# A change to a kernel

A Trainium2 kernel in Tile. Each change is traced through the code before it is run; then its result is given, and at the end why.

## The inputs

The reference program's inputs, by name, type and shape:

~~~text
x: float32 [1, 384, 384, 128]
L0_conv_norm_g: float32 [128]
L0_conv_norm_b: float32 [128]
L0_conv_Wl: float32 [128, 128]
L0_conv_bl: float32 [128]
L0_conv_Wlg: float32 [128, 128]
L0_conv_blg: float32 [128]
L0_conv_Wr: float32 [128, 128]
L0_conv_br: float32 [128]
L0_conv_Wrg: float32 [128, 128]
L0_conv_brg: float32 [128]
L0_conv_onorm_g: float32 [128]
L0_conv_onorm_b: float32 [128]
L0_conv_Wout: float32 [128, 128]
L0_conv_bout: float32 [128]
L0_conv_Wg: float32 [128, 128]
L0_conv_bg: float32 [128]
L1_conv_W_left: float32 [128, 128]
L1_conv_b_left: float32 [128]
L1_conv_W_right: float32 [128, 128]
L1_conv_b_right: float32 [128]
L1_conv_W_gate: float32 [128, 128]
L1_conv_b_gate: float32 [128]
L1_conv_W_eq: float32 [128, 128]
L1_conv_b_eq: float32 [128]
L1_conv_W_out: float32 [128, 128]
L1_conv_b_out: float32 [128]
L1_conv_ln_scale: float32 [128]
L1_conv_ln_bias: float32 [128]
~~~

## The kernel

This version passes the check below.

~~~python
from contextlib import ExitStack
import concourse.bass as bass
import concourse.tile as tile
from concourse import mybir
from concourse.masks import make_identity
from concourse._compat import with_exitstack
F32 = mybir.dt.float32
AF = mybir.ActivationFunctionType
ALU = mybir.AluOpType
PSUM = bass.MemoryType.PSUM
DRAM = bass.MemoryType.DRAM
P = 128
EPS = 1e-5
@with_exitstack
def triangle_then_gated_row_kernel(ctx: ExitStack, tc: tile.TileContext, a: dict, out: bass.AP):
    nc = tc.nc
    x = a["x"].rearrange("b i j c -> (b i) j c")
    y = out.rearrange("b i j c -> (b i) j c")
    N, _, C = x.shape
    H = a["L0_conv_Wl"].shape[1]
    assert C == P and H == P and N % P == 0
    NB = N // P
    G = 64
    NG = N // G
    XR = 8
    KEEP = 2
    RG = 4
    A = 9
    L = 4
    TR = 16
    cpool = ctx.enter_context(tc.tile_pool(name="const", bufs=1))
    dpool = ctx.enter_context(tc.tile_pool(name="scratch", bufs=1, space=DRAM))
    lr_d = dpool.tile([H, N, N, 2], F32, name="lr_d")
    core_d = dpool.tile([N, H, N], F32, name="core_d")
    rstd_d = dpool.tile([N, N], F32, name="rstd_d")
    xt_d = dpool.tile([C, N, NB, P], F32, name="xt_d")
    nd_d = dpool.tile([N, N], F32, name="nd_d")
    def seq(ins):
        return tc.keep_in_program_order(ins)
    def const(shape, name):
        return cpool.tile(shape, F32, tag=name, name=name)
    def load(dst, src, queue=nc.sync):
        seq(queue.dma_start(out=dst, in_=src))
    def column(name, queue=nc.sync):
        t = const([P, 1], "col_" + name)
        load(t, a[name].rearrange("(p o) -> p o", o=1), queue)
        return t
    def matrix(name):
        t = const([P, P], "mat_" + name)
        load(t, a[name])
        return t
    chunks = [(kb, ig, c) for kb in range(NB) for ig in range(NG) for c in range(G // XR)]
    kept = {(NB - 1, ig): None for ig in range(NG - KEEP, NG)}
    end2 = ctx.enter_context(ExitStack())
    with ExitStack() as ctx2:
        lrp = ctx2.enter_context(tc.tile_pool(name="lr", bufs=2))
        inp = [ctx2.enter_context(tc.tile_pool(name="p2in", bufs=2))]
        loaded2 = {}
        def load_h(h):
            if h < H:
                t = inp[h % 3 // 2].tile([P, NB, N, 2], F32, tag="lrh", name="lrh")
                src = lr_d[h].rearrange("(b p) i s -> p b (i s)", p=P)
                i1 = 2 * G * (NG - KEEP)
                dst = t.rearrange("p b i s -> p b (i s)")
                seq(nc.sync.dma_start(out=dst[:, :NB - 1], in_=src[:, :NB - 1]))
                seq(nc.sync.dma_start(out=dst[:, NB - 1, :i1], in_=src[:, NB - 1, :i1]))
                loaded2[h] = t
        with tc.tile_pool(name="p1x", bufs=6, side="right") as xp, \
             tc.tile_pool(name="p1w", bufs=6, side="right") as wp, \
             tc.tile_pool(name="p1s", bufs=5, side="right") as sp, \
             tc.tile_pool(name="p1z", bufs=6, side="right") as ztp, \
             tc.tile_pool(name="p1d", bufs=2, side="right") as dp, \
             tc.tile_pool(name="p1t", bufs=2, space=PSUM) as tps, \
             tc.tile_pool(name="p1p", bufs=3, space=PSUM) as pps:
            NQ = XR // 4
            AHEAD = NQ + 4
            HS = H // 8
            loaded, normed = {}, {}
            lr, full = {}, []
            def load_chunk(n, queue=nc.sync):
                if n < len(chunks):
                    kb, ig, c = chunks[n]
                    i0 = ig * G + c * XR
                    xt = xp.tile([P, XR, C], F32, tag="xt", name="xt")
                    seq(queue.dma_start(
                        out=xt, in_=x[i0:i0 + XR, kb * P:(kb + 1) * P, :].rearrange("i k c -> k i c")
                    ))
                    loaded[n] = xt
            for n in range(2):
                load_chunk(n)
            stage = lrp.tile([P, H, G, 2], F32, tag="lr", name="stage").rearrange("p h i s -> p (h i s)")
            wst, bst = stage[:, 0:4 * H], stage[:, 4 * H:8 * H]
            m1, d = stage[:, 8 * H:9 * H], stage[:, 9 * H:9 * H + 1]
            sides = ("l", "r", "lg", "rg")
            for n, w in enumerate(sides):
                load(wst[:, n * H:(n + 1) * H], a["L0_conv_W" + w], nc.scalar)
            g0, b0 = column("L0_conv_norm_g", nc.scalar), column("L0_conv_norm_b", nc.scalar)
            for n, b in enumerate(sides):
                load(bst[:, n * H:(n + 1) * H], a["L0_conv_b" + b].partition_broadcast(P), nc.scalar)
            for n in range(2, 6):
                load_chunk(n, nc.scalar)
            ident = const([P, P], "ident")
            make_identity(nc, ident)
            avg = const([P, P], "avg")
            seq(nc.vector.memset(avg, 1.0 / P))
            mhalf = const([P, 16], "mhalf")
            seq(nc.vector.memset(mhalf, -0.5))
            warm = const([P, 1], "warm")
            seq(nc.scalar.activation(warm, mhalf[:, 0:1], AF.Sigmoid))
            wz = const([P, 4 * H], "wz")
            p1 = pps.tile([P, 2, 4 * H], F32, tag="pr", name="p1")[:, 0]
            def fold():
                seq(nc.vector.tensor_sub(d, b0, g0))
                seq(nc.vector.tensor_scalar(m1, avg, d, None, ALU.mult))
                seq(nc.tensor.matmul(p1, lhsT=m1, rhs=wst, start=True, stop=True))
                seq(nc.vector.tensor_scalar(bst, bst, 1.0 / C, None, ALU.mult))
                seq(nc.vector.scalar_tensor_tensor(wst, wst, g0, bst, ALU.mult, ALU.add))
            def weights():
                for g in range(2):
                    gs = slice(g * 2 * H, (g + 1) * 2 * H)
                    seq(nc.vector.tensor_add(
                        wz[:, gs].rearrange("p (h s) -> p s h", s=2),
                        wst[:, gs].rearrange("p (s h) -> p s h", s=2),
                        p1[:, gs].rearrange("p (s h) -> p s h", s=2),
                    ))
            wc = const([P, C], "wc")
            bz = const([P, 1], "bz")
            later = []
            def after(kind, name):
                shape, view = ([P, 1], "(p o) -> p o") if kind == "col" else ([P, P], None)
                t = const(shape, kind + "_" + name)
                later.append((t, a[name].rearrange(view, o=1) if view else a[name]))
                return t
            go, bo = after("col", "L0_conv_onorm_g"), after("col", "L0_conv_onorm_b")
            wout0, bout0 = after("mat", "L0_conv_Wout"), after("col", "L0_conv_bout")
            wg0, bg0 = after("mat", "L0_conv_Wg"), after("col", "L0_conv_bg")
            wleft, bleft = after("mat", "L1_conv_W_left"), after("col", "L1_conv_b_left")
            weq, beq = after("mat", "L1_conv_W_eq"), after("col", "L1_conv_b_eq")
            wright, bright = after("mat", "L1_conv_W_right"), after("col", "L1_conv_b_right")
            wgate, bgate = after("mat", "L1_conv_W_gate"), after("col", "L1_conv_b_gate")
            wout1, bout1 = after("mat", "L1_conv_W_out"), after("col", "L1_conv_b_out")
            lns, lnb = const([P, C], "lns"), const([P, C], "lnb")
            later.append((lns, a["L1_conv_ln_scale"].partition_broadcast(P)))
            later.append((lnb, a["L1_conv_ln_bias"].partition_broadcast(P)))
            def late_weights():
                m2 = wp.tile([P, 4, C], F32, tag="z", name="m2", bufs=2)[:, 0]
                seq(nc.vector.tensor_scalar(m2, avg, go, -1.0, ALU.mult, ALU.mult))
                seq(nc.vector.tensor_add(wleft, wleft, weq))
                seq(nc.vector.tensor_add(bleft, bleft, beq))
                seq(nc.vector.tensor_scalar(lns, lns, -1.0, None, ALU.mult))
                return m2
            def late_products(m2):
                ps = tps.tile([P, 4, P], F32, tag="pt", name="pw")
                own = ((wleft, bleft), (wgate, bgate), (wright, bright))
                seq(nc.tensor.matmul(ps[:, 0], lhsT=m2, rhs=wout0, start=True, stop=True))
                seq(nc.tensor.matmul(ps[:, 1, 0:1], lhsT=wout0, rhs=bo, start=True, stop=True))
                for n, (w, b) in enumerate(own):
                    seq(nc.tensor.matmul(ps[:, 2, n:n + 1], lhsT=w, rhs=bout1, start=True, stop=True))
                seq(nc.vector.scalar_tensor_tensor(wc, wout0, go, ps[:, 0], ALU.mult, ALU.add))
                seq(nc.vector.tensor_add(bz, ps[:, 1, 0:1], bout0))
                for n, (w, b) in enumerate(own):
                    seq(nc.vector.tensor_sub(b, b, ps[:, 2, n:n + 1]))
                seq(nc.vector.tensor_scalar(bright, bright, float(N), None, ALU.mult))
            def stats(n, q, half):
                if q == 0 and half == 0:
                    normed[n] = [sp.tile(s, F32, tag=t, name=t) for t, s in
                                 (("st", [P, XR, 6]), ("mv", [P, XR, 2]), ("rs", [P, XR]), ("sd", [P, XR]))]
                st, mv, _, _ = normed[n]
                r0 = 4 * q + 2 * half
                for r in range(r0, r0 + 2):
                    seq(nc.vector.bn_stats(st[:, r, :], loaded[n][:, r, :]))
                for r in range(r0, r0 + 2):
                    seq(nc.vector.bn_aggr(mv[:, r, :], st[:, r, :]))
            def powers(n, q):
                if n == 0 or q == NQ - 1:
                    lo, hi = (4 * q if n == 0 else 0), 4 * q + 4
                    _, mv, rs, sd = normed[n]
                    mv, rs, sd = mv[:, lo:hi], rs[:, lo:hi], sd[:, lo:hi]
                    kb, ig, c = chunks[n]
                    if c == 0 and lo == 0:
                        nds[kb, ig] = dp.tile([P, G], F32, tag="nd", name="nd")
                    nd = nds[kb, ig][:, c * XR + lo:c * XR + hi]
                    seq(nc.gpsimd.tensor_scalar(sd, mv[:, :, 1], EPS, 1.0, ALU.add, ALU.mult))
                    seq(nc.gpsimd.tensor_tensor(rs, sd, mhalf[:, :hi - lo], ALU.pow))
                    seq(nc.gpsimd.tensor_tensor(sd, sd, rs, ALU.mult))
                    seq(nc.gpsimd.tensor_tensor(nd, mv[:, :, 0], sd, ALU.subtract))
            def shift(n, q):
                kb, ig, c = chunks[n]
                z = wp.tile([P, 4, C], F32, tag="z", name="z", bufs=2)
                nd = nds[kb, ig][:, c * XR + 4 * q:c * XR + 4 * q + 4]
                seq(nc.gpsimd.tensor_tensor(
                    z, loaded[n][:, 4 * q:4 * q + 4, :], nd.unsqueeze(2).to_broadcast([P, 4, C]), ALU.subtract
                ))
                return z
            def front(n, q, z):
                pt = tps.tile([P, 4, P], F32, tag="pt", name="pt")
                for r in range(4):
                    seq(nc.tensor.transpose(pt[:, r, :], z[:, r, :], ident))
                zt = zts[n, q] = ztp.tile([P, 4, P], F32, tag="zt", name="zt")
                seq(nc.scalar.copy(zt, pt))
            def store_zt(n, q):
                kb, ig, c = chunks[n]
                i0 = ig * G + c * XR + 4 * q
                seq(nc.sync.dma_start(out=xt_d[:, i0:i0 + 4, kb, :], in_=zts.pop((n, q))))
            def store_nd(kb, ig):
                pt = tps.tile([P, 4, P], F32, tag="pt", name="pt")
                seq(nc.tensor.transpose(pt[:G, 0], nds.pop((kb, ig)), ident))
                ndt = dp.tile([G, P], F32, tag="ndt", name="ndt")
                seq(nc.scalar.copy(ndt, pt[:G, 0]))
                seq(nc.sync.dma_start(out=nd_d[ig * G:(ig + 1) * G, kb * P:(kb + 1) * P], in_=ndt))
            def store_slice():
                if full:
                    kb, ig, hs, t = full.pop(0)
                    seq(nc.sync.dma_start(
                        out=lr_d[hs:hs + HS, kb * P:(kb + 1) * P, ig * G:(ig + 1) * G, :].rearrange(
                            "h k i s -> k h (i s)"),
                        in_=t[:, hs:hs + HS].rearrange("k h i s -> k h (i s)"),
                    ))
            def back(n, q, half):
                kb, ig, c = chunks[n]
                if c == 0 and q == 0 and half == 0:
                    lr[kb, ig] = lrp.tile([P, H, G, 2], F32, tag="lr", name="lr")
                t = lr[kb, ig]
                pr = pps.tile([P, 2, 4 * H], F32, tag="pr", name="pr")
                for r in range(2):
                    seq(nc.tensor.matmul(
                        pr[:, r, :], lhsT=zts[n, q][:, 2 * half + r, :], rhs=wz, start=True, stop=True
                    ))
                r0 = 4 * q + 2 * half
                rs = [normed[n][2][:, r:r + 1] for r in range(r0, r0 + 2)]
                sg = [wp.tile([P, 2 * H], F32, tag="sg", name="sg") for _ in range(2)]
                for r in range(2):
                    seq(nc.scalar.activation(sg[r], pr[:, r, 2 * H:], AF.Sigmoid, scale=rs[r]))
                for r in range(2):
                    seq(nc.vector.scalar_tensor_tensor(
                        t[:, :, c * XR + r0 + r, :],
                        pr[:, r, :2 * H].rearrange("k (h s) -> k h s", s=2),
                        rs[r],
                        sg[r].rearrange("k (h s) -> k h s", s=2),
                        ALU.mult, ALU.mult,
                    ))
                if c == G // XR - 1 and q == NQ - 1 and half == 1:
                    if (kb, ig) in kept:
                        kept[kb, ig] = t
                    else:
                        full.extend((kb, ig, hs, t) for hs in range(0, H, HS))
            steps = [(n, q) for n in range(len(chunks)) for q in range(NQ)]
            zs = {}
            nds, zts = {}, {}
            for k in range(AHEAD):
                for half in range(2):
                    stats(*steps[k], half)
                if k < AHEAD - 1:
                    powers(*steps[k])
                if k == 0:
                    fold()
                    zs[0] = shift(*steps[0])
                    front(*steps[0], zs.pop(0))
                if k == 1:
                    weights()
                    zs[1] = shift(*steps[1])
            for k, (n, q) in enumerate(steps):
                if k + 2 < len(steps):
                    zs[k + 2] = shift(*steps[k + 2])
                if k + AHEAD - 1 < len(steps):
                    powers(*steps[k + AHEAD - 1])
                for half in range(2):
                    back(n, q, half)
                    if half == 0 and k + 1 < len(steps):
                        front(*steps[k + 1], zs.pop(k + 1))
                    if k + AHEAD < len(steps):
                        stats(*steps[k + AHEAD], half)
                if q == NQ - 1:
                    del loaded[n], normed[n]
                    load_chunk(n + 6)
                    if chunks[n][2] == G // XR - 1:
                        store_nd(*chunks[n][:2])
                store_zt(n, q)
                store_slice()
                if k == 4:
                    for t, src in later:
                        load(t, src)
                if k == 20:
                    m2 = late_weights()
                if k == 21:
                    late_products(m2)
                if k == len(steps) - 2 * G // 4 + 16:
                    assert not full
                    for h in range(2):
                        load_h(h)
        spool, rp = (end2.enter_context(tc.tile_pool(name=n, bufs=b, side="right", reuse_waits="tile"))
                     for n, b in (("stats", 1), ("rstd", 2)))
        roots = {}
        def variance(b, s):
            if b not in roots:
                roots[b] = [rp.tile([P, N], F32, tag=n, name=n, bufs=c) for n, c in (("ve", NB), ("r", NB), ("m", 2))]
            ve, _, m = (w[:, s] for w in roots[b])
            seq(nc.vector.scalar_tensor_tensor(m, csum[:, b, s], 1.0 / (H * H), csum[:, b, s], ALU.mult, ALU.mult))
            seq(nc.vector.scalar_tensor_tensor(ve, csq[:, b, s], 1.0 / H, m, ALU.mult, ALU.subtract))
            seq(nc.vector.tensor_scalar(ve, ve, 0.0, EPS, ALU.max, ALU.add))
        def root(b, s=None):
            ve, r, _ = roots[b]
            seq(nc.scalar.activation(r, ve, AF.Sqrt))
        def inverse(b, s):
            _, r, m = (w[:, s] for w in roots[b])
            seq(nc.vector.reciprocal(m, r))
        def newton(b, s):
            ve, r, m = (w[:, s] for w in roots[b])
            seq(nc.vector.tensor_mul(r, m, m))
            seq(nc.vector.scalar_tensor_tensor(r, r, -0.5, ve, ALU.mult, ALU.mult))
            seq(nc.vector.scalar_tensor_tensor(r, r, 1.5, m, ALU.add, ALU.mult))
        with tc.tile_pool(name="p2r", bufs=2, side="right", reuse_waits="tile") as rrp, \
             tc.tile_pool(name="p2more", bufs=1, side="right", reuse_waits="tile") as more, \
             tc.tile_pool(name="p2out", bufs=2, side="right", reuse_waits="tile") as op, \
             tc.tile_pool(name="p2sq", bufs=1, side="right", reuse_waits="tile") as qp, \
             tc.tile_pool(name="p2ps", bufs=2, space=PSUM, reuse_waits="tile") as ps, \
             tc.tile_pool(name="p2one", bufs=1, space=PSUM, reuse_waits="tile") as ps1:
            csum = spool.tile([P, NB, N], F32, name="csum")
            csq = spool.tile([P, NB, N], F32, name="csq")
            seq(nc.vector.memset(csum, 0.0))
            seq(nc.vector.memset(csq, 0.0))
            inp.append(more)
            load_h(2)
            right = {}
            def fill(h):
                if h < H:
                    t = loaded2[h]
                    rr = right[h] = rrp.tile([P, NB, N], F32, tag="rr", name="rr")
                    i1 = G * (NG - KEEP)
                    seq(nc.gpsimd.tensor_copy(rr[:, :NB - 1], t[:, :NB - 1, :, 1]))
                    seq(nc.gpsimd.tensor_copy(rr[:, NB - 1, :i1], t[:, NB - 1, :i1, 1]))
                    for (kb, ig), lrt in kept.items():
                        i = slice(ig * G, (ig + 1) * G)
                        seq(nc.gpsimd.tensor_copy(t[:, kb, i, 0], lrt[:, h, :, 0]))
                        seq(nc.gpsimd.tensor_copy(rr[:, kb, i], lrt[:, h, :, 1]))
            fill(0)
            for h in range(H):
                fill(h + 1)
                t, rr = loaded2.pop(h), right.pop(h)
                pc = ps.tile([P, NB, 512], F32, tag="pc", name="pc")
                banks = [pc[:, ib, :N] for ib in range(NB)]
                order = [(kb, ib) for kb in range(NB) for ib in range(NB)]
                if h == H - 1:
                    banks[0] = ps1.tile([P, 512], F32, name="pc0")[:, :N]
                    order.sort(key=lambda o: o[1] > 0)
                    seq(nc.scalar.activation(warm, mhalf[:, 0:1], AF.Sqrt, scale=-1.0))
                for kb, ib in order:
                    seq(nc.tensor.matmul(
                        banks[ib], lhsT=t[:, kb, ib * P:(ib + 1) * P, 0], rhs=rr[:, kb],
                        start=(kb == 0), stop=(kb == NB - 1),
                    ))
                ct = op.tile([P, NB, N], F32, tag="ct", name="ct")
                sq = qp.tile([P, NB, N], F32, tag="sq", name="sq")
                to = core_d[:, h, :].rearrange("(b p) j -> p b j", p=P)
                if h < H - 1:
                    seq(nc.scalar.copy(ct, pc[:, :, :N]))
                    seq(nc.scalar.activation(sq, ct, AF.Square))
                    seq(nc.vector.tensor_add(csum, csum, ct))
                    seq(nc.vector.tensor_add(csq, csq, sq))
                    load_h(h + 3)
                    queue = nc.sync if h < H - 3 else nc.scalar
                    seq(queue.dma_start(out=to, in_=ct))
                else:
                    seq(nc.scalar.copy(ct[:, 0], banks[0]))
                    seq(nc.scalar.activation(sq[:, 0], ct[:, 0], AF.Square))
                    seq(nc.scalar.dma_start(out=to[:, 0], in_=ct[:, 0]))
                    seq(nc.vector.tensor_add(csum[:, 0], csum[:, 0], ct[:, 0]))
                    seq(nc.vector.tensor_add(csq[:, 0], csq[:, 0], sq[:, 0]))
                    variance(0, slice(0, N))
                    root(0)
                    inverse(0, slice(0, N))
                    newton(0, slice(0, N))
                    seq(nc.scalar.copy(ct[:, 1:], pc[:, 1:, :N]))
                    seq(nc.scalar.dma_start(out=to[:, 1:], in_=ct[:, 1:]))
                    seq(nc.gpsimd.tensor_tensor(sq[:, 1:], ct[:, 1:], ct[:, 1:], ALU.mult))
                    seq(nc.gpsimd.tensor_tensor(csum[:, 1:], csum[:, 1:], ct[:, 1:], ALU.add))
                    seq(nc.gpsimd.tensor_tensor(csq[:, 1:], csq[:, 1:], sq[:, 1:], ALU.add))
    with ExitStack() as ctx3:
        def pool(name, bufs, **kw):
            return ctx3.enter_context(tc.tile_pool(name=name, bufs=bufs, reuse_waits="tile", **kw))
        xp, fp, inp, op = pool("p3x", 6), pool("p3f", A + 4), pool("p3in", 3), pool("p3out", 3)
        wp, sp = pool("p3w", 4), pool("p3s", 4)
        lp = pool("p3l", 11)
        ps, ps2 = pool("p3ps", 4, space=PSUM), pool("p3ps2", 4, space=PSUM)
        def bank(name):
            return ps.tile([P, 512], F32, tag="bank", name=name)
        def work(name, pool=wp):
            return pool.tile([P, N], F32, tag=name, name=name)
        cols = [slice(b * P, (b + 1) * P) for b in range(NB)]
        lnsb = lns.unsqueeze(1).to_broadcast([P, NB, C])
        lnbb = lnb.unsqueeze(1).to_broadcast([P, NB, C])
        rows, yts, pair, quad, xin, xts, cin = {}, {}, {}, {}, {}, {}, {}
        def load_x(i0):
            if i0 < TR:
                xt = xin[i0] = xp.tile([P, RG, N], F32, tag="xt", name="xn")
                seq(nc.sync.dma_start(
                    out=xt.rearrange("p i (b c) -> p i b c", b=NB),
                    in_=x[i0:i0 + RG].rearrange("i (b p) c -> p i b c", p=P),
                ))
            elif i0 < N:
                xt = xts[i0] = xp.tile([P, RG, N], F32, tag="xt", name="xt")
                seq(nc.sync.dma_start(
                    out=xt.rearrange("p i j -> p (i j)"),
                    in_=nd_d[i0:i0 + RG].rearrange("i j -> (i j)").partition_broadcast(P),
                ))
        def add_x(i0):
            if TR <= i0 < N:
                seq(nc.gpsimd.dma_start(
                    out=xts[i0].rearrange("p i j -> p (i j)"),
                    in_=xt_d[:, i0:i0 + RG].rearrange("c i b k -> c (i b k)"), accum_op=ALU.add,
                ))
        def load_core(i0):
            if i0 < N:
                ct = inp.tile([P, RG, N], F32, tag="ct", name="ct")
                seq(nc.sync.dma_start(out=ct, in_=core_d[i0:i0 + RG].rearrange("i h j -> h i j")))
                rt = None
                if i0 > 0:
                    rt = inp.tile([P, RG, N], F32, tag="rt", name="rt")
                    seq(nc.sync.dma_start(
                        out=rt.rearrange("p i j -> p (i j)"),
                        in_=rstd_d[i0:i0 + RG].rearrange("i j -> (i j)").partition_broadcast(P),
                    ))
                cin[i0] = ct, rt
        firsts = list(range(0, N - 48, 8)) + list(range(N - 48, N, 4))
        group, sums, turn = {}, {}, []
        for i0, i1 in zip(firsts, firsts[1:] + [N]):
            sums[i1 + 2] = i0, i1
            for i in range(i0, i1):
                group[i] = i0, i - i0
                t = turn[-1] + 1 if i else 0
                turn.append(max(i1 + 3, t - (i0 >= N - 48 and i % 8 == 1 and t > i + 7)))
        assert turn[N - 5:] == list(range(N + 2, N + 7))
        at = {t: [i for i in range(N) if turn[i] == t] for t in range(N + 7)}
        def store_rstd(b):
            seq(nc.sync.dma_start(out=rstd_d[b * P:(b + 1) * P, :], in_=roots[b][1]))
        def front(f):
            r = rows.get(f - L)
            if r:
                pg = bank("pg")
                seq(nc.tensor.matmul(pg[:, :N], lhsT=wg0, rhs=r["xT"], start=True, stop=True))
                gT = r["gT"] = work("gT", fp)
                seq(nc.scalar.activation(gT, pg[:, :N], AF.Sigmoid, bias=bg0))
            if f < N:
                i0, n = f // RG * RG, f % RG
                if f >= TR:
                    xT = xts[i0][:, n]
                else:
                    xT = work("xT", fp)
                    pxt = ps2.tile([P, 512], F32, tag="py", name="pxt") if f < A else bank("pxt")
                    for s in cols:
                        seq(nc.tensor.transpose(pxt[:, s], xin[i0][:, n, s], ident))
                    if 4 <= f < A:
                        seq(nc.vector.tensor_copy(xT, pxt[:, :N]))
                    else:
                        seq(nc.scalar.copy(xT, pxt[:, :N]))
                rows[f] = {"xT": xT}
        def right_sums(i0, i1):
            q = quad[i0]
            pq = bank("pq")
            seq(nc.tensor.matmul(pq[:, :i1 - i0], lhsT=wright, rhs=q["tot"][:, :i1 - i0], start=True, stop=True))
            q["rsum"] = sp.tile([P, 8], F32, tag="rsum", name="rsum")
            seq(nc.vector.tensor_scalar(q["rsum"][:, :i1 - i0], pq[:, :i1 - i0], bright, None, ALU.add))
        def scale_core(i):
            ct, rt = cin[i // RG * RG]
            cs = rows[i]["cs"] = work("cs")
            if rt is None:
                pb = bank("pb")
                one = ident[:, i:i + 1].to_broadcast([P, P])
                seq(nc.tensor.matmul(pb[:, :N], lhsT=one, rhs=roots[0][1], start=True, stop=True))
                seq(nc.vector.tensor_mul(cs, ct[:, i % RG], pb[:, :N]))
            else:
                seq(nc.gpsimd.tensor_tensor(cs, ct[:, i % RG], rt[:, i % RG], ALU.mult))
        def layer0(i):
            r = rows[i]
            m, n = group[i]
            if n == 0:
                quad[m] = {"tot": sp.tile([P, 8], F32, tag="tot", name="tot")}
            pr = bank("pr")
            seq(nc.tensor.matmul(pr[:, :N], lhsT=wc, rhs=r["cs"], start=True, stop=True))
            seq(nc.vector.scalar_tensor_tensor(pr[:, :N], pr[:, :N], bz, r["gT"], ALU.add, ALU.mult))
            x1T = r["x1T"] = work("x1T", lp)
            seq(nc.vector.scalar_tensor_tensor(
                x1T, pr[:, :N], bout1, r["xT"], ALU.add, ALU.add, accum_out=quad[m]["tot"][:, n:n + 1]
            ))
        def out_matrix(i):
            wo = rows[i]["wo"] = wp.tile([P, C], F32, tag="wo", name="wo")
            m, n = group[i]
            seq(nc.scalar.activation(wo, wout1, AF.Copy, scale=quad[m]["rsum"][:, n:n + 1]))
        def gated_left(i):
            r = rows[i]
            pg2, pl = bank("pg2"), bank("pl")
            seq(nc.tensor.matmul(pg2[:, :N], lhsT=wgate, rhs=r["x1T"], start=True, stop=True))
            seq(nc.tensor.matmul(pl[:, :N], lhsT=wleft, rhs=r["x1T"], start=True, stop=True))
            g2 = work("g2")
            seq(nc.scalar.activation(g2, pg2[:, :N], AF.Sigmoid, bias=bgate))
            u = r["u"] = work("u", lp)
            seq(nc.vector.scalar_tensor_tensor(u, pl[:, :N], bleft, g2, ALU.add, ALU.mult))
        def layer1(i, py):
            r = rows[i]
            r["py"] = py
            for s in cols:
                seq(nc.tensor.matmul(py[:, s], lhsT=r["u"][:, s], rhs=r["wo"], start=True, stop=False))
                seq(nc.tensor.matmul(
                    py[:, s], lhsT=r["x1T"][:, s], rhs=ident, start=False, stop=True, is_transpose=True
                ))
        def stats1(i):
            py = rows[i]["py"]
            m, n = divmod(i, 2)
            if n == 0:
                pair[m] = [sp.tile(s, F32, tag=k, name=k) for k, s in
                           (("mv", [P, 2, NB, 2]), ("rs", [P, 2, NB]), ("nm", [P, 2, NB]))]
            mv, rs, nm = pair[m]
            st = sp.tile([P, NB, 6], F32, tag="st", name="st")
            for b in range(NB):
                seq(nc.vector.bn_stats(st[:, b, :], py[:, cols[b]]))
            for b in range(NB):
                seq(nc.vector.bn_aggr(mv[:, n, b, :], st[:, b, :]))
            if n == 1:
                seq(nc.gpsimd.tensor_scalar(rs, mv[:, :, :, 1], EPS, 1.0, ALU.add, ALU.mult))
                seq(nc.gpsimd.tensor_tensor(
                    rs, rs, mhalf[:, :2 * NB].rearrange("p (a b) -> p a b", b=NB), ALU.pow
                ))
                seq(nc.gpsimd.tensor_tensor(nm, mv[:, :, :, 0], rs, ALU.mult))
                seq(nc.gpsimd.tensor_scalar(rs, rs, -1.0, 0.0, ALU.mult, ALU.add))
        def norm1(i):
            m, n = divmod(i, 2)
            mv, rs, nm = pair[m]
            py = rows[i]["py"]
            for b, s in enumerate(cols):
                seq(nc.scalar.activation(
                    py[:, s], py[:, s], AF.Identity, bias=nm[:, n, b:b + 1], scale=rs[:, n, b:b + 1]
                ))
        def last(i):
            i0, n = i // RG * RG, i % RG
            if n == 0:
                yts[i] = op.tile([P, RG, NB, C], F32, tag="yt", name="yt")
            yt = yts[i0][:, n]
            py = rows.pop(i)["py"]
            seq(nc.vector.tensor_tensor(yt, py[:, :N].rearrange("p (b c) -> p b c", b=NB), lnsb, ALU.mult))
            seq(nc.gpsimd.tensor_tensor(yt, yt, lnbb, ALU.add))
        def store(i0):
            seq(nc.sync.dma_start(out=y[i0:i0 + RG].rearrange("i (b p) c -> p i b c", p=P), in_=yts.pop(i0)))
        for i0 in range(0, 4 * RG, RG):
            load_x(i0)
        load_core(0)
        store_rstd(0)
        load_core(RG)
        pieces = [(variance, b, s) for b in range(1, NB) for s in cols]
        pieces += [(root, b, None) for b in range(1, NB)]
        pieces += [(step, b, s) for b in range(1, NB) for step in (inverse, newton) for s in cols]
        f, fetched, added = 0, TR, TR
        for t in range(N + 3):
            while f < min(N + L, t + max(L, A - t // 3)):
                front(f)
                f += 1
            if t % RG == 0:
                load_core(t + 2 * RG)
            if t >= 2 and fetched <= f + 16:
                load_x(fetched)
                fetched += RG
            if t >= 7 and added <= f + 8:
                add_x(added)
                added += RG
            if t < N:
                scale_core(t)
            if t >= 16 and t % 3 == 0 and pieces:
                step, b, s = pieces.pop(0)
                step(b, s)
                if step is root:
                    step, b, s = pieces.pop(0)
                    step(b, s)
                if step is newton and s == cols[-1]:
                    store_rstd(b)
            done = at.get(t - 3, [])
            for i in done:
                last(i)
            if t in sums:
                right_sums(*sums[t])
            if 2 <= t < N + 2:
                layer0(t - 2)
            for i in at[t + 1]:
                if i < N - 3:
                    out_matrix(i)
            if t >= 3:
                gated_left(t - 3)
            for i in at[t]:
                layer1(i, ps2.tile([P, 512], F32, tag="py", name="py"))
                stats1(i)
            for i in at.get(t - 2, []):
                norm1(i)
            for i in done:
                if i % RG == RG - 1:
                    store(i - RG + 1)
        for i in range(N - 3, N):
            out_matrix(i)
        for i in range(N - 4, N):
            layer1(i, ps2.tile([P, 512], F32, tag="py", name="py") if i == N - 4 else bank("py"))
        last(N - 7)
        for i in range(N - 4, N):
            stats1(i)
            if i < N - 2:
                norm1(i - 2)
                last(i - 2)
        for i in range(N - 4, N):
            norm1(i)
            last(i)
            if i == N - 4:
                store(N - 8)
            seq(nc.sync.dma_start(
                out=y[i].rearrange("(b p) c -> p b c", p=P), in_=yts[N - RG][:, i % RG]
            ))
_INS = [
    "x",
    "L0_conv_norm_g", "L0_conv_norm_b", "L0_conv_Wl", "L0_conv_bl", "L0_conv_Wlg", "L0_conv_blg",
    "L0_conv_Wr", "L0_conv_br", "L0_conv_Wrg", "L0_conv_brg", "L0_conv_onorm_g", "L0_conv_onorm_b",
    "L0_conv_Wout", "L0_conv_bout", "L0_conv_Wg", "L0_conv_bg",
    "L1_conv_W_left", "L1_conv_b_left", "L1_conv_W_right", "L1_conv_b_right", "L1_conv_W_gate",
    "L1_conv_b_gate", "L1_conv_W_eq", "L1_conv_b_eq", "L1_conv_W_out", "L1_conv_b_out",
    "L1_conv_ln_scale", "L1_conv_ln_bias",
]
def kernel(**inputs):
    import numpy as np
    import concourse.bacc as bacc
    from concourse.bass_utils import run_bass_kernel_spmd
    nc = bacc.Bacc("TRN2", target_bir_lowering=False, num_devices=1)
    arrays, aps = {}, {}
    for name in _INS:
        v = np.ascontiguousarray(inputs[name])
        arrays[f"in_{name}_dram"] = v
        aps[name] = nc.dram_tensor(f"in_{name}_dram", v.shape, mybir.dt.from_np(v.dtype), kind="ExternalInput").ap()
    out = nc.dram_tensor("out_0_dram", inputs["x"].shape, F32, kind="ExternalOutput").ap()
    with tile.TileContext(nc, schedule_with_timeline_sim=True) as tc:
        triangle_then_gated_row_kernel(tc, aps, out)
    r = run_bass_kernel_spmd(nc, [arrays], core_ids=[0])
    return r.results[0]["out_0_dram"]
~~~

## The check

Each version is built for the chip and then run in the instruction-level simulator with its race detector on. The run must end, and the outputs must be finite and agree with the reference within bounds. A version can fail by a data race, a semaphore race, a deadlock, NaN or inf, wrong values, a read of memory that it has not written, or a refusal by the build. The simulator fills memory that was never written with NaN and refuses most reads of bytes that still belong to an earlier tile. Tile gives a tile its slot at its first write; tiles of one tag take their slots in the order in which the code first writes them, while other ready work may be reordered; a deadlock over slots is found when the kernel is built. The race detector takes semaphore waits and drains, with what follows from them, as order. Queue order serves between TensorE's matmuls and transposes, except in the row-tile case below; on another engine it does not order a compute instruction's write after an earlier compute instruction's read, whatever the distance. It also counts as data races, when nothing orders them, two engines on one PSUM bank and 32-partition quadrant, reads included; two matmuls from different row tiles of one tiling mode into one bank and quadrant; and two Pool instructions in which different Q7 cores both read or both write the same 16 partitions, the cores being counted from each operand's start partition. A wait on an engine's compute instruction covers its earlier compute instructions. Most reads of SBUF or PSUM bytes last written under another tensor's name are refused, padding included.

## Change 1, to the kernel above

~~~diff
--- before.py
+++ after.py
@@ -421,16 +421,16 @@
                         in_=rstd_d[i0:i0 + RG].rearrange("i j -> (i j)").partition_broadcast(P),
                     ))
                 cin[i0] = ct, rt
-        firsts = list(range(0, N - 48, 8)) + list(range(N - 48, N, 4))
+        firsts = list(range(0, N - 48, 8)) + list(range(N - 48, N - 8, 4)) + list(range(N - 8, N, 2))
         group, sums, turn = {}, {}, []
         for i0, i1 in zip(firsts, firsts[1:] + [N]):
             sums[i1 + 2] = i0, i1
             for i in range(i0, i1):
                 group[i] = i0, i - i0
                 t = turn[-1] + 1 if i else 0
-                turn.append(max(i1 + 3, t - (i0 >= N - 48 and i % 8 == 1 and t > i + 7)))
-        assert turn[N - 5:] == list(range(N + 2, N + 7))
-        at = {t: [i for i in range(N) if turn[i] == t] for t in range(N + 7)}
+                turn.append(max(i1 + 3, t - (i0 >= N - 48 and i % 8 == 1 and t > i + 7 or i in (N - 7, N - 3))))
+        assert turn[N - 8:] == [N - 1, N - 1, N, N + 1, N + 2, N + 2, N + 3, N + 4]
+        at = {t: [i for i in range(N) if turn[i] == t] for t in range(N + 5)}
         def store_rstd(b):
             seq(nc.sync.dma_start(out=rstd_d[b * P:(b + 1) * P, :], in_=roots[b][1]))
         def front(f):
@@ -503,9 +503,11 @@
                 seq(nc.tensor.matmul(
                     py[:, s], lhsT=r["x1T"][:, s], rhs=ident, start=False, stop=True, is_transpose=True
                 ))
+        def place(i):
+            return (i, 0) if i >= N - 2 else divmod(i, 2)
         def stats1(i):
             py = rows[i]["py"]
-            m, n = divmod(i, 2)
+            m, n = place(i)
             if n == 0:
                 pair[m] = [sp.tile(s, F32, tag=k, name=k) for k, s in
                            (("mv", [P, 2, NB, 2]), ("rs", [P, 2, NB]), ("nm", [P, 2, NB]))]
@@ -515,15 +517,17 @@
                 seq(nc.vector.bn_stats(st[:, b, :], py[:, cols[b]]))
             for b in range(NB):
                 seq(nc.vector.bn_aggr(mv[:, n, b, :], st[:, b, :]))
-            if n == 1:
+            if i >= N - 2:
+                mv, rs, nm = mv[:, :1], rs[:, :1], nm[:, :1]
+            if n == 1 or i >= N - 2:
                 seq(nc.gpsimd.tensor_scalar(rs, mv[:, :, :, 1], EPS, 1.0, ALU.add, ALU.mult))
                 seq(nc.gpsimd.tensor_tensor(
-                    rs, rs, mhalf[:, :2 * NB].rearrange("p (a b) -> p a b", b=NB), ALU.pow
+                    rs, rs, mhalf[:, :rs.shape[1] * NB].rearrange("p (a b) -> p a b", b=NB), ALU.pow
                 ))
                 seq(nc.gpsimd.tensor_tensor(nm, mv[:, :, :, 0], rs, ALU.mult))
                 seq(nc.gpsimd.tensor_scalar(rs, rs, -1.0, 0.0, ALU.mult, ALU.add))
         def norm1(i):
-            m, n = divmod(i, 2)
+            m, n = place(i)
             mv, rs, nm = pair[m]
             py = rows[i]["py"]
             for b, s in enumerate(cols):
@@ -537,7 +541,8 @@
             yt = yts[i0][:, n]
             py = rows.pop(i)["py"]
             seq(nc.vector.tensor_tensor(yt, py[:, :N].rearrange("p (b c) -> p b c", b=NB), lnsb, ALU.mult))
-            seq(nc.gpsimd.tensor_tensor(yt, yt, lnbb, ALU.add))
+            engine = nc.gpsimd if i < N - 1 else nc.vector
+            seq(engine.tensor_tensor(yt, yt, lnbb, ALU.add))
         def store(i0):
             seq(nc.sync.dma_start(out=y[i0:i0 + RG].rearrange("i (b p) c -> p i b c", p=P), in_=yts.pop(i0)))
         for i0 in range(0, 4 * RG, RG):
@@ -579,8 +584,7 @@
             if 2 <= t < N + 2:
                 layer0(t - 2)
             for i in at[t + 1]:
-                if i < N - 3:
-                    out_matrix(i)
+                out_matrix(i)
             if t >= 3:
                 gated_left(t - 3)
             for i in at[t]:
@@ -591,21 +595,18 @@
             for i in done:
                 if i % RG == RG - 1:
                     store(i - RG + 1)
-        for i in range(N - 3, N):
-            out_matrix(i)
-        for i in range(N - 4, N):
-            layer1(i, ps2.tile([P, 512], F32, tag="py", name="py") if i == N - 4 else bank("py"))
-        last(N - 7)
-        for i in range(N - 4, N):
-            stats1(i)
-            if i < N - 2:
-                norm1(i - 2)
-                last(i - 2)
+        out_matrix(N - 1)
+        for i in range(N - 2, N):
+            layer1(i, bank("py"))
+        last(N - 6)
+        stats1(N - 2)
+        norm1(N - 5)
+        last(N - 5)
+        stats1(N - 1)
+        store(N - 8)
         for i in range(N - 4, N):
             norm1(i)
             last(i)
-            if i == N - 4:
-                store(N - 8)
             seq(nc.sync.dma_start(
                 out=y[i].rearrange("(b p) c -> p b c", p=P), in_=yts[N - RG][:, i % RG]
             ))
~~~

### Trace

**1. The hunks.**
- `firsts`: the last 8 rows form groups of 2. This touches `tot`, `rsum`, `sums` and `group`.
- `turn`: at rows N-7 and N-3 the new `or` term takes one turn off `t`. There is a new assert, and `at` covers 0..N+4.
- `place(i)`: rows N-2 and N-1 get their own `pair` entries (tags `mv`, `rs`, `nm` in `sp`, 4 slots).
- `stats1`: those two rows work on `[:, :1]` views, and the width of `mhalf` follows `rs.shape[1]`.
- `last`: the bias add of row N-1 moves to the Vector engine.
- In the loop, `out_matrix` loses its guard.
- The tail handles only layer1 of N-2 and N-1 (tag `bank`), with `last`, `norm1` and `store` rearranged.

**2. The assert.** Offsets are relative to N. For early rows `turn` is i+11, so row -49 gets -38. Rows -48 and -47 both get -37, since -36 > -40. The same step back occurs at -39 (both -30), at -31 (both -23), and at -23 (t=-15 > -16, both -16). At -15, t=-8 is not above -8, so there is no step and it gets -8. Then -14 to -9 get -7, -6, -5 (row -12, with i1+3=-5), -4, -3, -2.

Row -8 gets max(-3,-1) = -1. Row -7 has t=0, the new `or` term takes 1, and it gets -1. Row -6 gets 0 and -5 gets +1. Row -4 gets max(1,2)=+2, and -3 has t=3 less 1, so +2. Row -2 gets +3 and -1 gets +4. The list is N-1, N-1, N, N+1, N+2, N+2, N+3, N+4, so the assert holds. The largest key read, `at[t + 1]` at t=N+2, is N+3, which exists.

**3. Is each group sum complete when read?** `sums[i1 + 2]` gives t = N-4, N-2, N, N+2 for the four pairs. The loop ends at t=N+2, so all are run. `layer0(t - 2)` writes the column of row i1-1 at t=i1+1, one trip before. `tot[:, :2]` therefore has both columns written by `accum_out`.

The earliest `out_matrix` of each pair is at turn-1. Rows -8 and -7 are at N-2 after the sum at N-4, and row -6 is at N-1 after N-2. Rows -4 and -3 are at N+1 after N. Row -2 is at N+2, where `right_sums` stands earlier in the same trip. Row -1 is done after the loop. All of them have their `rsum`.

**4. `rsum` and `tot` slots.** The order is -16, -12, -8, -6, -4, -2. The `rsum` of -4 (t=N) takes the slot of -16, and -2 (t=N+2) takes that of -12, last read by row -9 at t=N-3. The `rsum` of -6 takes that of the group at -20, already read. Each `tot` dies at its own `right_sums`. None of these slots waits for later work.

**5. Do `u` and `x1T` exist at the earlier turns?** `gated_left(t - 3)` precedes `layer1` in a trip. Row -7 is used at N-1, when rows through -4 are done. Row -3 is used at N+2, when rows through -1 are done. Turns only move earlier, so the 11 slots in `lp` hold at least as easily as under the 11-turn lag.

**6. `wo`, 4 slots.** Rows -8 and -7 are written at N-2, -6 at N-1, -5 at N, and -4 and -3 at N+1. Row -2 is written at N+2, and -1 after the loop. Row -3 reuses the slot of -7, consumed at N-1. Row -2 reuses that of -6, consumed at N. Row -1 reuses that of -5, consumed at N+1. Rows -4 and -7 reuse those of -8 and -11, also consumed before.

**7. PSUM `py`, 4 slots: can the doubled turns deadlock?** A row holds its bank from its turn k until `last` at the top of trip k+3, before that trip's layer1.
- Turns (-3,-2,-1): 1+1+2 = 4.
- Turns (-1,0,+1): 2+1+1 = 4.
- Turns (0,+1,+2): 1+1+2 = 4.

At t=N+2, `done` is rows -8 and -7. With those gone, -6, -5, -4 and -3 fill the pool exactly. The two tail rows use `bank("py")` from the other 4-bank pool, whose `pq`, `pg2` and `pl` readers all stand earlier. The limit is met without exceeding it.

**8. Every row normalised once, in order?** In the loop, `norm1` covers turns up to N, so up to row -6 at t=N+2. Its pair's `rs` is computed by `stats1(N-5)` at t=N+1. Rows -8 and -7 share a turn: both stats run at N-1 and both norms at N+1. `last` in the loop covers turns up to N-1, so up to row -7.

The tail does `last(N-6)`, `norm1(N-5)`, `last(N-5)`, then `norm1` and `last` for -4..-1. The stats of -4 and -3 ran at N+2, and those of -2 and -1 are in the tail. Each row appears once.

`store(N - 8)` comes after `last` of -8, -7, -6 and -5. In the loop, its `i % RG == RG - 1` trigger would need row -5 in `done`, which never happens. So `yts.pop` occurs once. `yts[N-4]` is created by `last(N-4)` before its DMA reads column 0.

**9. The private statistics.** Keys N-2 and N-1 exceed every i//2 up to N/2-2, so they do not collide. For both rows n=0, so a fresh tile is made and `mv[:, 0]` is written by `bn_aggr`. The views are `mv[:, :1]` [P,1,NB,2] and `rs` [P,1,NB], and `mhalf[:, :NB]` rearranges to [P,1,NB]. Shapes agree, and `mhalf` is written over 16 columns.

Does anything read the unwritten half? `norm1` uses `place(i)`, so n=0 and only `nm[:, 0, b]` and `rs[:, 0, b]` are read. Slots: the extra entry, N-1, takes that of pair (-8,-7), whose norms ran at t=N+1. Entry N-2 takes that of (-10,-9), also finished.

**10. The Vector bias add.** It has two SBUF inputs and an SBUF output in fp32, all starting at partition 0, so the quadrant hazard in the Trainium skill's "VectorE: DVE Perf Modes" is absent. It reads `yt` just written by the same engine. That page says DRAIN does not make such a read safe. Both accesses name one tile, so Tile tracks the read-after-write and adds the wait. The output DMA reads the same tile and waits likewise.

**11. Bank sharing.** ACT writes `py` in `norm1`, DVE reads it in `bn_stats` and `last`, and PE writes it. All are on one tile, so its dependencies serialise them, and no two live tiles share a bank.

**12. Forecast.** No fault was found in order, slots or shapes. The riskiest new place is the `py` pool filled exactly at t=N+2. It is closed by `done = at.get(t - 3, [])` with `last(i)` running before `layer1`. The tail rows are closed by `bank("py")`. The version is expected to pass.

Verdict before the run: it passes the check (chance of passing: 91 in 100).

### Result

The version passed the check. It also gave the right result on a Trainium2 chip.

## Why change 1 passed

A near version deadlocked:

~~~text
DeadlockException: Deadlock detected!
Tile py_33620 (needed by I-33621, InstMatmult from kernel.py::502) is waiting for a slot of tag 'py' (without tag= or offset=, a tile's tag is its name) of pool 'p3ps2' (bufs=4); all of that tag's slots are held by py_33493, py_33539, py_33556, py_33603.
If the tiles on a line above must be live at the same time, raise bufs= for their tag or give some of them another tag.
  line 632, in kernel: with tile.TileContext(nc, schedule_with_timeline_sim=True) as tc:
~~~

From that version to this one:

~~~diff
--- before.py
+++ after.py
@@ -429,6 +429,6 @@
                 group[i] = i0, i - i0
                 t = turn[-1] + 1 if i else 0
-                turn.append(max(i1 + 3, t - (i0 >= N - 48 and i % 8 == 1 and t > i + 7 or i in (N - 7, N - 5))))
-        assert turn[N - 8:] == [N - 1, N - 1, N, N, N + 1, N + 2, N + 3, N + 4]
+                turn.append(max(i1 + 3, t - (i0 >= N - 48 and i % 8 == 1 and t > i + 7 or i in (N - 7, N - 3))))
+        assert turn[N - 8:] == [N - 1, N - 1, N, N + 1, N + 2, N + 2, N + 3, N + 4]
         at = {t: [i for i in range(N) if turn[i] == t] for t in range(N + 5)}
         def store_rstd(b):
@@ -601,4 +601,5 @@
         last(N - 6)
         stats1(N - 2)
+        norm1(N - 5)
         last(N - 5)
         stats1(N - 1)
~~~

The narrowest place is tag `py` of pool `p3ps2`, with 4 slots. A row takes a slot at its `layer1`, in trip `turn[i]`, and gives it back at `last`, run for `done = at.get(t - 3, [])` at the top of trip `turn[i] + 3`. So the turns of any three successive trips may hold at most four rows.

With `i in (N - 7, N - 3)` the turns of rows N-10 to N-3 are N-3, N-2, N-1, N-1, N, N+1, N+2, N+2. The windows ending at N-1, N, N+1 and N+2 each hold exactly four.

The near version used `(N - 7, N - 5)`, which puts rows N-6 and N-5 both at N. Row N-9 (turn N-2) is released only at N+1, so trip N needs N-9, N-8, N-7, N-6 and N-5: five. The message shows this count: four held tiles and a matmult waiting for a fifth. Tying them to these rows is by count, since the message names no rows. The wait cannot end, because `seq` keeps `stats1(N-5)`, which reads the missing tile, ahead of `last(N-9)` on the Vector engine.

The deciding rule comes from the code and the message: a fixed slot count against a release in program order. The passing run on the chip is reported.

The trace in hindsight. Step 7 decided it, with the release at trip k+3 and sums of four per window. Step 7 printed three windows and left out turns (-2, -1, 0), the first one the near version overfilled; recounted for this version it is 1+2+1 = 4, so the conclusion stands. Recounting also confirms the turns of step 2, the `rsum` and `wo` slots of steps 4 and 6, and the rows normalised in step 8. The run settles the doubts over the private statistics of step 9 and the Vector add of step 10 for the check, and the separate chip result gave right values. No step rested on left-out lines.

To carry over. When a change moves rows to earlier turns, recount every window of successive turns between a tile's first write and its release against `bufs`, including the window just after each doubled turn. A second doubled turn too close to the first can need one slot more than the pool has.
